# A change to a kernel

A Trainium2 kernel in Tile for eight cores. Each change is traced through the code before it is run; then its result is given, and at the end why.

## The inputs

From the reference program:

~~~python
kernel_name = 'mk_audio_tower_d2_tok_audfeat512_r4_7dc85b'
~~~

The reference program's inputs, by name, type and shape, before any split over the cores:

~~~text
x: bfloat16 [8, 64, 750]
L0_tok_weight: bfloat16 [128, 64, 9]
L0_tok_bias: bfloat16 [128]
L0_attn_Wq: bfloat16 [128, 64]
L0_attn_bq: bfloat16 [64]
L0_attn_Wk: bfloat16 [128, 64]
L0_attn_bk: bfloat16 [64]
L0_attn_Wv: bfloat16 [128, 128]
L0_attn_bv: bfloat16 [128]
L0_attn_gamma: bfloat16 [128]
L0_attn_beta: bfloat16 [128]
L0_ffn_Wr: bfloat16 [128, 8]
L0_ffn_W1: bfloat16 [8, 128, 512]
L0_ffn_b1: bfloat16 [8, 512]
L0_ffn_W2: bfloat16 [8, 512, 128]
L0_ffn_b2: bfloat16 [8, 128]
L1_attn_Wq: bfloat16 [128, 128]
L1_attn_bq: bfloat16 [128]
L1_attn_Wk: bfloat16 [128, 128]
L1_attn_bk: bfloat16 [128]
L1_attn_Wv: bfloat16 [128, 128]
L1_attn_bv: bfloat16 [128]
L1_attn_Wo: bfloat16 [128, 128]
L1_attn_bo: bfloat16 [128]
L1_ffn_Wr: bfloat16 [128, 8]
L1_ffn_br: bfloat16 [8]
L1_ffn_W1: bfloat16 [8, 128, 512]
L1_ffn_b1: bfloat16 [8, 512]
L1_ffn_W2: bfloat16 [8, 512, 128]
L1_ffn_b2: bfloat16 [8, 128]
~~~

## The kernel

This version passes the check below. Lines that stand in the diff are not repeated here, as marked.

~~~python
import numpy as np
import concourse.bass as bass
from concourse import mybir
BF = mybir.dt.bfloat16
F32 = mybir.dt.float32
ACT = mybir.ActivationFunctionType
ALU = mybir.AluOpType
AX = mybir.AxisListType
T = 750
TP = 768
NT = 6
HALF = 375
EPS = 1e-5
# ... lines 14 to 19 stand in the diff
def kernel(tc, ins, outs):
    nc = tc.nc
    out = outs[0]
    V, S, G, PE, SP = nc.vector, nc.scalar, nc.gpsimd, nc.tensor, nc.sync
    with (
        tc.sbuf_pool(name="const", bufs=1) as cp,
        tc.sbuf_pool(name="wts", bufs=1) as wp,
        tc.sbuf_pool(name="act", bufs=1) as ap_,
        tc.sbuf_pool(name="wk", bufs=4) as wk,
        tc.sbuf_pool(name="big", bufs=2) as big,
        tc.sbuf_pool(name="s3", bufs=4) as s3,
        tc.psum_pool(name="pA", bufs=2) as pA,
        tc.psum_pool(name="pB", bufs=2) as pB,
        tc.psum_pool(name="pC", bufs=2) as pC,
    ):
        def psA():
            return pA.tile([128, 1024], F32, name="psA", tag="psA")
        def psB(dt=F32):
            return pB.tile([128, 512 if dt == F32 else 1024], dt, name="psB" if dt == F32 else "psBh", tag="psB")
        def psC(dt=F32):
            return pC.tile([128, 512 if dt == F32 else 1024], dt, name="psC" if dt == F32 else "psCh", tag="psC")
        x_sb = cp.tile([128, 784], BF, name="x_sb")
        wc = cp.tile([128, 576], BF, name="wc")
        V.memset(x_sb[:, 0:4], 0.0)
        V.memset(x_sb[:, 753:784], 0.0)
        SP.dma_start(out=wc[:], in_=ins["L0_tok_weight"].rearrange("o c k -> o (c k)"))
        S.dma_start(out=x_sb[0:64, 4:754], in_=ins["x"][0, :, :])
        SP.dma_start(out=x_sb[64:128, 3:753], in_=ins["x"][0, :, :])
        ones_b = cp.tile([128, 128], BF, name="ones_b")
        zero_b = cp.tile([128, 128], BF, name="zero_b")
        V.memset(ones_b[:], 1.0)
        V.memset(zero_b[:], 0.0)
        ident = cp.tile([128, 128], BF, name="ident")
        maskb = cp.tile([128, 128], BF, name="maskb")
        G.affine_select(out=ident[:], in_=ones_b[:], pattern=[[-1, 128]], compare_op=ALU.is_equal, fill=0.0, base=0, channel_multiplier=1)
        G.affine_select(out=maskb[:], in_=zero_b[:], pattern=[[-1, 128]], compare_op=ALU.is_ge, fill=-1e30, base=0, channel_multiplier=1)
        identf = cp.tile([128, 128], F32, name="identf")
# ... lines 57 to 64 stand in the diff
        e_f = cp.tile([8, 1], F32, name="e_f")
        V.memset(e_f[:], float(np.e))
        onesr = ones_b[0:1, :]
        def row(name, n, eng=SP):
            t = cp.tile([1, n], BF, name="r_" + name)
            eng.dma_start(out=t[:], in_=ins[name].rearrange("(o n) -> o n", o=1))
            return t
        def bcast(name, n, eng=SP):
            t = cp.tile([128, n], BF, name="b_" + name)
            eng.dma_start(out=t[:], in_=ins[name].rearrange("(o n) -> o n", o=1).to_broadcast([128, n]))
            return t
        tokb = row("L0_tok_bias", 128)
        wq0 = wp.tile([128, 64], BF, name="wq0")
        wk0 = wp.tile([128, 64], BF, name="wk0")
        wv0 = wp.tile([128, 128], BF, name="wv0")
        SP.dma_start(out=wk0[:], in_=ins["L0_attn_Wk"][:, :])
        SP.dma_start(out=wq0[:], in_=ins["L0_attn_Wq"][:, :])
        SP.dma_start(out=wv0[:], in_=ins["L0_attn_Wv"][:, :])
        bk0r = row("L0_attn_bk", 64)
        bq0r = row("L0_attn_bq", 64)
        bv0b = bcast("L0_attn_bv", 128)
        gam = bcast("L0_attn_gamma", 128)
        bet = bcast("L0_attn_beta", 128)
        p = np.arange(128)
        sel_np = np.zeros((128, 128), np.float32)
        sel_np[:8] = (p[None, :] % 8 == np.arange(8)[:, None])
        mj_np = (p[:, None] // 8 == np.arange(16)[None, :]).astype(np.float32)
        j = (p // 8).astype(np.float64)
        tab = np.zeros((128, 2 * NITER + 1), np.float64)
        w = 2.0
        tab[:, 0] = -1.0 + j * w / 16
        for i in range(NITER):
            A = w / 16
# ... lines 98 to 109 stand in the diff
            SP.dma_start(out=wr[:], in_=ins[f"L{L}_ffn_Wr"][:, :])
            SP.dma_start(out=b1r[:], in_=ins[f"L{L}_ffn_b1"][:, :])
            return wr, b1r
        def load_w1(L):
            w1 = wp.tile([128, 8, 512], BF, name=f"w1_{L}")
            for h_ in range(4):
                SP.dma_start(out=w1[:, 2 * h_:2 * h_ + 2, :], in_=ins[f"L{L}_ffn_W1"][2 * h_:2 * h_ + 2].rearrange("e d f -> d e f"))
            return w1
        def load_w2(L):
            w2 = wp.tile([128, 8, 4, 128], BF, name=f"w2_{L}")
            for h_ in range(4):
                SP.dma_start(
                    out=w2[:, 2 * h_:2 * h_ + 2], in_=ins[f"L{L}_ffn_W2"][2 * h_:2 * h_ + 2].rearrange("e (p c) d -> p e c d", c=4)
                )
            return w2
        wr_0, b1r_0 = ffn_small(0)
        SP.dma_start(out=cst[:], in_=cst_d[:])
        w1_0 = load_w1(0)
        w2_0 = load_w2(0)
        b2b_0 = wp.tile([128, 8, 128], BF, name="b2b_0")
        SP.dma_start(out=b2b_0[:].rearrange("p e d -> p (e d)"), in_=ins["L0_ffn_b2"].rearrange("(o e) d -> o (e d)", o=1).to_broadcast([128, 1024]))
        wq1 = wp.tile([128, 128], BF, name="wq1")
        wk1 = wp.tile([128, 128], BF, name="wk1")
        wv1 = wp.tile([128, 128], BF, name="wv1")
        wo1 = wp.tile([128, 128], BF, name="wo1")
        SP.dma_start(out=wk1[:], in_=ins["L1_attn_Wk"][:, :])
        SP.dma_start(out=wq1[:], in_=ins["L1_attn_Wq"][:, :])
        SP.dma_start(out=wv1[:], in_=ins["L1_attn_Wv"][:, :])
        SP.dma_start(out=wo1[:], in_=ins["L1_attn_Wo"][:, :])
        bq1r = row("L1_attn_bq", 128)
        bk1r = row("L1_attn_bk", 128)
        bv1b = bcast("L1_attn_bv", 128)
        bo1b = bcast("L1_attn_bo", 128)
        br1b = bcast("L1_ffn_br", 8)
        wr_1, b1r_1 = ffn_small(1)
        b2r_1 = wp.tile([8, 128], BF, name="b2r_1")
        SP.dma_start(out=b2r_1[:], in_=ins["L1_ffn_b2"][:, :])
        w1_1 = load_w1(1)
        w2_1 = load_w2(1)
        wT = cp.tile([128, 5, 128], BF, name="wT")
        wcv = wc[:].rearrange("o (c k) -> o k c", k=9)
        wc2 = cp.tile([128, 9, 64], BF, name="wc2")
        V.tensor_copy(out=wc2[:, 0:4, :], in_=wcv[:, 0:4, :])
        S.copy(out=wc2[:, 4:9, :], in_=wcv[:, 4:9, :])
        pw = psB(BF)
        for k in range(5):
            n = 2 if k < 4 else 1
            PE.transpose(pw[0:64 * n, 128 * k:128 * k + 128], wc2[:, 2 * k:2 * k + n, :].rearrange("o k c -> o (k c)"), ident[:])
        V.tensor_copy(out=wT[:, 0:4, :], in_=pw[:, 0:512].rearrange("p (k o) -> p k o", k=4))
        S.copy(out=wT[0:64, 4, :], in_=pw[0:64, 512:640])
        hp = psA()
        for t in range(NT):
            t0 = 128 * t
            o = hp[:, t * 128:t * 128 + 128]
            for k in range(5):
                kk = 128 if k < 4 else 64
                PE.matmul(o, x_sb[0:kk, t0 + 2 * k:t0 + 2 * k + 128], wT[0:kk, k, :], start=(k == 0), stop=False)
            PE.matmul(o, onesr, tokb[:], start=False, stop=True)
        h = ap_.tile([128, NT, 128], F32, name="h")
        def stats(srcs):
            n = len(srcs)
            st = wk.tile([128, n, 6], F32, name=f"st{n}")
            mv = wk.tile([128, n, 2], F32, name=f"mv{n}")
            for i, s in enumerate(srcs):
# ... lines 174 to 185 stand in the diff
            V.tensor_scalar(ve[:], mv[:, :, 1], EPS, None, ALU.add)
            G.tensor_tensor(out=rs[:], in0=ve[:], in1=pwc[:, 0:1].to_broadcast([128, n]), op=ALU.pow)
            return rs
        def normT(srcs, mv, rs, zb, dstT, c0, use_act=True):
            n = len(srcs)
            if use_act:
                nb = wk.tile([128, n], F32, name=f"nb{n}")
                V.scalar_tensor_tensor(out=nb[:], in0=mv[:, :, 0], scalar=-1.0, in1=rs[:], op0=ALU.mult, op1=ALU.mult)
            pt = psB(BF)
            for i, s in enumerate(srcs):
                if use_act and i % 3 == 2:
                    S.activation(zb[:, i, :], s, ACT.Identity, bias=nb[:, i:i + 1], scale=rs[:, i:i + 1])
                else:
                    V.tensor_scalar(zb[:, i, :], s, mv[:, i, 0:1], rs[:, i:i + 1], ALU.subtract, ALU.mult)
                PE.transpose(pt[:, i * 128:i * 128 + 128], zb[:, i, :], ident[:])
            for a in range(0, n, 3):
                m = min(n, a + 3)
                (S.copy if (use_act and (a // 3) % 2 == 0) else V.tensor_copy)(out=dstT[:, c0 + a * 128:c0 + m * 128], in_=pt[:, a * 128:m * 128])
        zb0 = ap_.tile([128, NT, 128], BF, name="zb0")
# ... lines 205 to 211 stand in the diff
        hb = ap_.tile([128, NT, 128], F32, name="hb")
        G.tensor_tensor(out=zbv[:], in0=zb0[:], in1=bv0b[:, None, :].to_broadcast([128, NT, 128]), op=ALU.add)
        G.tensor_tensor(out=hb[:], in0=h[:], in1=bet[:, None, :].to_broadcast([128, NT, 128]), op=ALU.add)
        def col(r, n, dst):
            pt = psC()
            PE.matmul(pt[0:n, 0:1], r, ones_b[0:1, 0:1], start=True, stop=True)
            V.tensor_copy(out=dst, in_=pt[0:n, 0:1])
        bk0 = cp.tile([64, 1], F32, name="bk0")
        bq0 = cp.tile([64, 1], F32, name="bq0")
        col(bk0r[:], 64, bk0[:])
        col(bq0r[:], 64, bq0[:])
        qT = ap_.tile([64, TP], BF, name="qT")
        kT = ap_.tile([64, TP], BF, name="kT")
        for hh in range(2):
            for (dst, wt, bc, eng) in ((kT, wk0, bk0, V), (qT, wq0, bq0, S)):
                ps = psC()
                PE.matmul(ps[0:64, 0:384], wt[:], z0T[:, 384 * hh:384 * hh + 384], start=True, stop=True)
                if eng is V:
                    V.tensor_scalar(dst[:, 384 * hh:384 * hh + 384], ps[0:64, 0:384], bc[:], None, ALU.add)
                else:
                    S.activation(dst[:, 384 * hh:384 * hh + 384], ps[0:64, 0:384], ACT.Identity, bias=bc[:], scale=1.0)
        v0 = ap_.tile([128, NT, 128], BF, name="v0")
        for hh in range(2):
            ps = psC()
            for i in range(3):
                t = 3 * hh + i
                PE.matmul(ps[:, i * 128:i * 128 + 128], z0T[:, t * 128:t * 128 + 128], wv0[:], start=True, stop=True)
            S.copy(out=v0[:, 3 * hh:3 * hh + 3, :].rearrange("p t d -> p (t d)"), in_=ps[:, 0:384])
        z2T = ap_.tile([128, TP], BF, name="z2T")
        zb2 = ap_.tile([128, NT, 128], BF, name="zb2")
        y = s3.tile([128, NT, 128], F32, name="y", tag="s3")
        t1 = s3.tile([128, NT, 128], F32, name="t1", tag="s3")
        for g in range(2):
            for t in range(3 * g, 3 * g + 3):
                t0 = t * 128
                W = t0 + 128
                ps = psA()
                for c0 in range(0, W, 512):
                    c1 = min(W, c0 + 512)
                    PE.matmul(ps[:, c0:c1], qT[:, t0:t0 + 128], kT[:, c0:c1], start=True, stop=(c1 < W))
                PE.matmul(ps[:, t0:W], ident[:], maskb[:], start=False, stop=True)
                nm = wk.tile([128, 1], F32, name="nm")
                den = wk.tile([128, 1], F32, name="den")
                V.reduce_max(out=nm[:], in_=ps[:, 0:W], axis=AX.X, negate=True)
                pr = wk.tile([128, TP], BF, name="pr", bufs=2)
                S.activation(pr[:, 0:W], ps[:, 0:W], ACT.Exp, bias=nm[:], scale=1.0, accum_out=den[:])
                ptp = psB(BF)
                for kt in range(t + 1):
                    PE.transpose(ptp[:, kt * 128:kt * 128 + 128], pr[:, kt * 128:kt * 128 + 128], ident[:])
                pT = wk.tile([128, TP], BF, name="pT", bufs=2)
                (S.copy if t % 2 else V.tensor_copy)(out=pT[:, 0:W], in_=ptp[:, 0:W])
                po = psC()
                for kt in range(t + 1):
                    PE.matmul(po[:, 0:128], pT[:, kt * 128:kt * 128 + 128], v0[:, kt, :], start=(kt == 0), stop=(kt == t))
                rd = wk.tile([128, 1], F32, name="rd")
                V.reciprocal(out=rd[:], in_=den[:])
# ... lines 268 to 281 stand in the diff
        pt = psC()
        PE.matmul(pt[0:8, 0:1], wsq[:], ones_f[:, 0:1], start=True, stop=True)
        bnd = cp.tile([8, 1], F32, name="bnd")
        V.tensor_scalar(bnd[:], pt[0:8, 0:1], 128.0 * 1.04, 1e-30, ALU.mult, ALU.add)
        def b1cols(b1r, L):
            pt_ = psC(BF)
            b1 = wp.tile([128, 4, 8], F32, name=f"b1_{L}")
            v_ = b1r[:].rearrange("e (p c) -> e c p", c=4)
            for c in range(4):
                PE.transpose(pt_[:, c * 8:c * 8 + 8], v_[:, c, :], ident[0:8, 0:8])
# ... lines 292 to 298 stand in the diff
        ps = psA()
        for hh in range(2):
            PE.matmul(ps[0:8, 512 * hh:512 * hh + HALF], wr_0[:], z2T[:, HALF * hh:HALF * (hh + 1)], start=True, stop=True)
        V.tensor_copy(out=lgT[:, 0:HALF], in_=ps[0:8, 0:HALF])
        S.copy(out=lgT[:, HALF:T], in_=ps[0:8, 512:512 + HALF])
        lgA = s3.tile([8, T + 2], F32, name="lgA", tag="s3")
        with tc.collective(replica_groups=GROUPS, shared_outs=[lgA[:]], sems=1) as cc:
            (s0,) = cc.sems
            cc.remote_dma_broadcast_einops(lgA[:], lgT[:], remote_sem=s0, rearrange="R S n -> S R n")
            cc.wait_inc(s0, 16, acquire=[lgA[:]])
        ms = ap_.tile([8, 2], F32, name="ms")
        nml = ap_.tile([8, 1], F32, name="nml")
        V.reduce_max(out=nml[:], in_=lgT[:, 0:T], axis=AX.X, negate=True)
        V.tensor_scalar(ms[:, 0:1], nml[:], -1.0, None, ALU.mult)
        peT = s3.tile([8, T], F32, name="peT", tag="s3")
# ... lines 314 to 320 stand in the diff
        V.tensor_scalar(tabv[:], tabs, lgR[:, T:T + 1], None, ALU.mult)
        thr = tabv[:, 0:1]
        junk = ap_.tile([128, T], BF, name="junk")
# ... lines 324 to 330 stand in the diff
            kk = wk.tile([128, 1], F32, name="kk")
            j16 = wk.tile([128, 16], F32, name="j16")
            V.tensor_scalar(j16[:], pc[:, 0:16], float(CAP), None, ALU.is_ge, ALU.add, accum_out=kk[:])
            thr_t = wk.tile([128, 1], F32, name="thr")
            V.scalar_tensor_tensor(out=thr_t[:], in0=kk[:], scalar=tabv[:, 1 + i:2 + i], in1=thc[:], op0=ALU.mult, op1=ALU.add)
            thr = thr_t[:]
        thA = ap_.tile([1, 8], F32, name="thA")
        msA = ap_.tile([8, 8, 2], F32, name="msA")
        with tc.collective(replica_groups=GROUPS, shared_outs=[thA[:], msA[:]], sems=2) as cc:
            s0, s1 = cc.sems
            cc.remote_dma_broadcast_einops(msA[:], ms[:], remote_sem=s1, repeat="R e c -> S e R c")
            cc.remote_dma_broadcast_einops(thA[:], thr[0:1, 0:1], remote_sem=s0, repeat="R p c -> S p (R c)")
            cc.wait_inc(s1, 16, acquire=[msA[:]])
            cc.wait_inc(s0, 16, acquire=[thA[:]])
        gm = wk.tile([8, 1], F32, name="gm")
        V.reduce_max(out=gm[:], in_=msA[:, :, 0], axis=AX.X)
        dm = wk.tile([8, 9], F32, name="dm")
        V.tensor_scalar(dm[:, 0:8], msA[:, :, 0], gm[:], None, ALU.subtract)
        V.tensor_scalar(dm[:, 8:9], ms[:, 0:1], gm[:], None, ALU.subtract)
        ex = wk.tile([8, 9], F32, name="ex")
        G.tensor_tensor(out=ex[:], in0=e_f[:, 0:1].to_broadcast([8, 9]), in1=dm[:], op=ALU.pow)
        gs = wk.tile([8, 1], F32, name="gs")
        j8 = wk.tile([8, 8], F32, name="j8")
        V.scalar_tensor_tensor(out=j8[:], in0=ex[:, 0:8], scalar=1.0, in1=msA[:, :, 1], op0=ALU.mult, op1=ALU.mult, accum_out=gs[:])
        V.reciprocal(out=gs[:], in_=gs[:])
        fac = wk.tile([8, 1], F32, name="fac")
        V.tensor_tensor(out=fac[:], in0=gs[:], in1=ex[:, 8:9], op=ALU.mult)
        V.tensor_scalar(peT[:], peT[:], fac[:], None, ALU.mult)
        lgk = ap_.tile([128, NT, 8], F32, name="lgk")
        prk = ap_.tile([128, NT, 8], F32, name="prk")
# ... lines 361 to 373 stand in the diff
        coef = ap_.tile([128, NT, 8], F32, name="coef")
        V.tensor_tensor(out=coef[:], in0=lgk[:], in1=thb[:, None, :].to_broadcast([128, NT, 8]), op=ALU.is_ge)
        V.tensor_tensor(out=coef[:], in0=coef[:], in1=prk[:], op=ALU.mult)
        gT = ap_.tile([128, 8, 4, TP], BF, name="gT")
        oe = big.tile([128, NE, NT, 128], BF, name="oe", tag="big")
        V.memset(oe[96:128, :, 5, :], 0.0)
        def w1_lhs(w1, e, c):
            return w1[:, e, :].rearrange("d (p c) -> d c p", c=4)[:, c, :]
        def w2_f0(e):
            for (ts_, te) in ((0, 4), (4, 6)):
                ps = psB()
                for t in range(ts_, te):
                    n = min(128, T - t * 128)
# ... lines 387 to 398 stand in the diff
                for hh in range(2):
                    PE.matmul(ps[:, 512 * hh:512 * hh + HALF], w1_lhs(w1_0, e, c), z2T[:, HALF * hh:HALF * (hh + 1)], start=True, stop=True)
                S.activation(
                    gT[:, e, c, 0:T].rearrange("p (a b) -> p a b", a=2),
                    ps[:].rearrange("p (a b) -> p a b", a=2)[:, :, 0:HALF], ACT.Gelu, bias=b1_0[:, c, e:e + 1], scale=1.0
                )
# ... lines 405 to 417 stand in the diff
        for t in range(NT):
            o = fa[t // 3][:, (t % 3) * 128:(t % 3) * 128 + 128]
            for e in range(NE):
                PE.matmul(o, diag[:, e, t, :], oe[:, e, t, :], start=(e == 0), stop=(e == NE - 1))
        z3T = ap_.tile([128, TP], BF, name="z3T")
        zb3 = ap_.tile([128, NT, 128], BF, name="zb3")
        for g in range(2):
            V.tensor_tensor(
                out=h[:, 3 * g:3 * g + 3, :], in0=h[:, 3 * g:3 * g + 3, :],
                in1=fa[g][:, 0:384].rearrange("p (t d) -> p t d", t=3), op=ALU.add
# ... lines 428 to 463 stand in the diff
                t = 3 * hh + i
                PE.matmul(ps[:, i * 128:i * 128 + 128], z3T[:, t * 128:t * 128 + 128], wv1[:], start=True, stop=True)
            V.tensor_tensor(
# ... lines 467 to 586 stand in the diff
~~~

## The check

Each version is built for the chip and then run in the instruction-level simulator with its race detector on. The run must end, and the outputs must be finite and agree with the reference within bounds. A version can fail by a data race, a semaphore race, a deadlock, NaN or inf, wrong values, a read of memory that it has not written, or a refusal by the build. The simulator fills memory that was never written with NaN and refuses most reads of bytes that still belong to an earlier tile. Tile gives a tile its slot at its first write; tiles of one tag take their slots in the order in which the code first writes them, while other ready work may be reordered; a deadlock over slots is found when the kernel is built. The race detector takes semaphore waits and drains, with what follows from them, as order. Queue order serves between TensorE's matmuls and transposes, except in the row-tile case below; on another engine it does not order a compute instruction's write after an earlier compute instruction's read, whatever the distance. It also counts as data races, when nothing orders them, two engines on one PSUM bank and 32-partition quadrant, reads included; two matmuls from different row tiles of one tiling mode into one bank and quadrant; and two Pool instructions in which different Q7 cores both read or both write the same 16 partitions, the cores being counted from each operand's start partition. A wait on an engine's compute instruction covers its earlier compute instructions. Most reads of SBUF or PSUM bytes last written under another tensor's name are refused, padding included.

## Change 1, to the kernel above

~~~diff
--- before.py
+++ after.py
@@ -14,6 +14,7 @@
 CAP = 1024
 NE = 8
 NITER = 6
+ALPHA = 0.125
 GROUPS = [list(range(8))]
 def input_shard_spec():
     return {"x": (("core_a", "core_b", "hbm"), None, None)}
@@ -57,8 +58,6 @@
         V.tensor_copy(out=identf[:], in_=ident[:])
         ones_f = cp.tile([128, 128], F32, name="ones_f")
         V.memset(ones_f[:], 1.0)
-        epst = cp.tile([128, 1], F32, name="epst")
-        V.memset(epst[:], EPS)
         pwc = cp.tile([128, 2], F32, name="pwc")
         V.memset(pwc[:, 0:1], -0.5)
         V.memset(pwc[:, 1:2], 0.5)
@@ -98,12 +97,14 @@
             tab[:, 1 + i] = A
             tab[:, 1 + NITER + i] = -A + j * (A / 16 - A)
             w = A
-        cst_np = np.concatenate([sel_np, mj_np, tab.astype(np.float32)], axis=1).astype(np.float32)
+        hm = ((p[:, None] // 16) % 4 == np.arange(4)[None, :]).astype(np.float32)
+        cst_np = np.concatenate([sel_np, mj_np, tab.astype(np.float32), hm], axis=1).astype(np.float32)
         cst_d = nc.inline_tensor(cst_np)
         cst = cp.tile([128, cst_np.shape[1]], F32, name="cst")
         sel = cst[0:8, 0:128]
         mj = cst[:, 128:144]
         tabs = cst[:, 144:144 + 2 * NITER + 1]
+        hmask = cst[:, 145 + 2 * NITER:149 + 2 * NITER]
         def ffn_small(L):
             wr = wp.tile([128, 8], BF, name=f"wr_{L}")
             b1r = wp.tile([8, 512], BF, name=f"b1r_{L}")
@@ -174,12 +175,6 @@
                 V.bn_stats(out=st[:, i, :], in_=s)
                 V.bn_aggr(out=mv[:, i, :], in_=st[:, i, :])
             return mv
-        def rstd_act(mv, n):
-            ln = wk.tile([128, n], F32, name=f"ln{n}")
-            rs = wk.tile([128, n], F32, name=f"rs{n}")
-            S.activation(ln[:], mv[:, :, 1], ACT.Ln, bias=epst[:], scale=1.0)
-            S.activation(rs[:], ln[:], ACT.Exp, scale=-0.5)
-            return rs
         def rstd_pool(mv, n):
             ve = wk.tile([128, n], F32, name=f"ve{n}")
             rs = wk.tile([128, n], F32, name=f"rp{n}")
@@ -205,7 +200,7 @@
         z0T = ap_.tile([128, TP], BF, name="z0T")
         src = [hp[:, t * 128:t * 128 + 128] for t in range(NT)]
         mv = stats(src)
-        rs = rstd_act(mv, NT)
+        rs = rstd_pool(mv, NT)
         normT(src, mv, rs, zb0, z0T, 0)
         S.copy(out=h[:].rearrange("p t d -> p (t d)"), in_=hp[:, 0:768])
         zbv = ap_.tile([128, NT, 128], BF, name="zbv")
@@ -268,14 +263,14 @@
                 V.scalar_tensor_tensor(out=y[:, t, :], in0=po[:, 0:128], scalar=rd[:], in1=zbv[:, t, :], op0=ALU.mult, op1=ALU.add)
             tl = list(range(3 * g, 3 * g + 3))
             mv = stats([y[:, t, :] for t in tl])
-            rs = rstd_act(mv, 3)
+            rs = rstd_pool(mv, 3)
             for i, t in enumerate(tl):
                 V.scalar_tensor_tensor(out=t1[:, t, :], in0=y[:, t, :], scalar=mv[:, i, 0:1], in1=gam[:], op0=ALU.subtract, op1=ALU.mult)
             for i, t in enumerate(tl):
                 V.scalar_tensor_tensor(out=h[:, t, :], in0=t1[:, t, :], scalar=rs[:, i:i + 1], in1=hb[:, t, :], op0=ALU.mult, op1=ALU.add)
             src = [h[:, t, :] for t in tl]
             mv = stats(src)
-            rs = rstd_act(mv, 3)
+            rs = rstd_pool(mv, 3)
             normT(src, mv, rs, zb2[:, 3 * g:3 * g + 3, :], z2T, 384 * g)
         wsq = cp.tile([128, 8], F32, name="wsq")
         V.tensor_tensor(out=wsq[:], in0=wr_0[:], in1=wr_0[:], op=ALU.mult)
@@ -292,7 +287,6 @@
             V.tensor_copy(out=b1[:], in_=pt_[:, 0:32].rearrange("p (c e) -> p c e", c=4))
             return b1
         b1_0 = b1cols(b1r_0, 0)
-        b1_1 = b1cols(b1r_1, 1)
         lgT = s3.tile([8, T + 2], F32, name="lgT", tag="s3")
         G.tensor_tensor(out=lgT[:, T:T + 1], in0=bnd[:], in1=pwc[0:8, 1:2], op=ALU.pow)
         V.memset(lgT[:, T + 1:T + 2], 0.0)
@@ -314,7 +308,7 @@
         S.activation(peT[:], lgT[:, 0:T], ACT.Exp, bias=nml[:], scale=1.0, accum_out=ms[:, 1:2])
         lgR = s3.tile([128, T + 2], F32, name="lgR", tag="s3")
         for (c0, c1) in ((0, 376), (376, 752)):
-            ps = psB()
+            ps = psC()
             PE.matmul(ps[:, 0:c1 - c0], sel, lgA[:, c0:c1], start=True, stop=True)
             V.tensor_copy(out=lgR[:, c0:c1], in_=ps[:, 0:c1 - c0])
         tabv = wk.tile([128, 2 * NITER + 1], F32, name="tabv")
@@ -324,7 +318,7 @@
         for i in range(NITER):
             cnt = wk.tile([128, 1], F32, name="cnt")
             V.tensor_scalar(junk[:], lgR[:, 0:T], thr, None, ALU.is_ge, ALU.add, accum_out=cnt[:])
-            pc = psB()
+            pc = psC()
             PE.matmul(pc[:, 0:16], cnt[:].to_broadcast([128, 128]), mj, start=True, stop=True)
             thc = wk.tile([128, 1], F32, name="thc")
             V.tensor_tensor(out=thc[:], in0=thr, in1=tabv[:, 1 + NITER + i:2 + NITER + i], op=ALU.add)
@@ -361,13 +355,13 @@
         V.memset(lgk[:, 5, :], 0.0)
         V.memset(prk[:, 5, :], 0.0)
         for (srcT, dst) in ((lgT, lgk), (peT, prk)):
-            pt = psB()
+            pt = psC()
             for t in range(NT):
                 n = min(128, T - t * 128)
                 PE.transpose(pt[0:n, t * 8:t * 8 + 8], srcT[:, t * 128:t * 128 + n], identf[0:8, 0:8])
             V.tensor_copy(out=dst[:, 0:5, :], in_=pt[:, 0:40].rearrange("p (t e) -> p t e", t=5))
             V.tensor_copy(out=dst[0:110, 5, :], in_=pt[0:110, 40:48])
-        pt = psB()
+        pt = psC()
         PE.matmul(pt[:, 0:8], ones_f[0:1, :], thA[:], start=True, stop=True)
         thb = wk.tile([128, 8], F32, name="thb")
         V.tensor_copy(out=thb[:], in_=pt[:, 0:8])
@@ -387,12 +381,13 @@
                     for c in range(4):
                         PE.matmul(ps[0:n, (t - ts_) * 128:(t - ts_ + 1) * 128], gT[:, e, c, t * 128:t * 128 + n], w2_0[:, e, c, :], start=(c == 0), stop=(c == 3))
                 m = te - ts_ if te < 6 else 1
-                V.tensor_tensor(
+                EV = G if e < 5 else V
+                EV.tensor_tensor(
                     out=oe[:, e, ts_:ts_ + m, :], in0=ps[:, 0:m * 128].rearrange("p (t d) -> p t d", t=m),
                     in1=b2b_0[:, e:e + 1, :].to_broadcast([128, m, 128]), op=ALU.add
                 )
                 if te == 6:
-                    V.tensor_tensor(out=oe[0:110, e, 5, :], in0=ps[0:110, 128:256], in1=b2b_0[0:110, e, :], op=ALU.add)
+                    EV.tensor_tensor(out=oe[0:110, e, 5, :], in0=ps[0:110, 128:256], in1=b2b_0[0:110, e, :], op=ALU.add)
         for e in range(NE):
             for c in range(4):
                 ps = psA()
@@ -405,13 +400,28 @@
             if e > 0:
                 w2_f0(e - 1)
         w2_f0(NE - 1)
+        onesm = cp.tile([128, 128], BF, name="onesm")
+        V.memset(onesm[:], 1.0 / 128)
+        onesa = cp.tile([128, 128], BF, name="onesa")
+        V.memset(onesa[:], ALPHA)
+        nbe = cp.tile([8, 8, 128], BF, name="nbe")
+        V.tensor_scalar(nbe[:], ident[0:8, 0:8, None].to_broadcast([8, 8, 128]), -1.0 / (128 * ALPHA), None, ALU.mult)
+        for e in range(NE):
+            ps = psC()
+            PE.matmul(ps[:], onesm[:], w1_1[:, e, :], start=True, stop=False)
+            PE.matmul(ps[:], nbe[:, e, :], b1r_1[:], start=False, stop=True)
+            V.tensor_tensor(out=w1_1[:, e, :], in0=w1_1[:, e, :], in1=ps[:], op=ALU.subtract)
+        ps = psC()
+        PE.matmul(ps[:, 0:8], onesa[:], wr_1[:], start=True, stop=True)
+        br1c = cp.tile([128, 8], F32, name="br1c")
+        V.tensor_tensor(out=br1c[:], in0=br1b[:], in1=ps[:, 0:8], op=ALU.subtract)
         fa = [psC(), psC()]
         diag = big.tile([128, NE, NT, 128], BF, name="diag", tag="big")
         for e in range(NE):
             for t in range(NT):
                 d = diag[:, e, t, :]
                 cf = coef[:, t, e:e + 1]
-                if t in (2, 5):
+                if t == 5:
                     G.tensor_scalar(d, ident[:], cf, None, ALU.mult)
                 else:
                     V.tensor_scalar(d, ident[:], cf, None, ALU.mult)
@@ -428,36 +438,30 @@
             )
             src = [h[:, t, :] for t in range(3 * g, 3 * g + 3)]
             mv = stats(src)
-            rs = rstd_act(mv, 3)
+            rs = rstd_pool(mv, 3)
             normT(src, mv, rs, zb3[:, 3 * g:3 * g + 3, :], z3T, 384 * g)
-        wqp = wp.tile([128, 2, 4, 32], BF, name="wqp")
-        wkp = wp.tile([128, 2, 4, 32], BF, name="wkp")
-        bp = cp.tile([1, 2, 2, 4, 32], BF, name="bp")
-        G.memset(wqp[:], 0.0)
-        G.memset(wkp[:], 0.0)
-        G.memset(bp[:], 0.0)
-        G.tensor_copy(out=wqp[:, :, :, 0:16], in_=wq1[:].rearrange("p (g j d) -> p g j d", g=2, j=4))
-        G.tensor_copy(out=wkp[:, :, :, 0:16], in_=wk1[:].rearrange("p (g j d) -> p g j d", g=2, j=4))
-        G.tensor_copy(out=bp[:, 0, :, :, 0:16], in_=bk1r[:].rearrange("p (g j d) -> p g j d", g=2, j=4))
-        G.tensor_copy(out=bp[:, 1, :, :, 0:16], in_=bq1r[:].rearrange("p (g j d) -> p g j d", g=2, j=4))
-        bqk = cp.tile([128, 4], F32, name="bqk")
-        pt = psC()
-        for i in range(4):
-            PE.matmul(pt[:, i:i + 1], bp[0:1, i // 2, i % 2, :, :].rearrange("p j d -> p (j d)"), ones_b[0:1, 0:1], start=True, stop=True)
-        V.tensor_copy(out=bqk[:], in_=pt[:, 0:4])
-        q1 = ap_.tile([128, 2, TP], BF, name="q1")
-        k1 = ap_.tile([128, 2, TP], BF, name="k1")
+        def col128(r):
+            pt_ = psC()
+            PE.matmul(pt_[:, 0:1], r, ones_b[0:1, 0:1], start=True, stop=True)
+            c_ = cp.tile([128, 1], F32, name="bc1", bufs=2)
+            V.tensor_copy(out=c_[:], in_=pt_[:, 0:1])
+            return c_
+        bq1 = col128(bq1r[:])
+        bk1 = col128(bk1r[:])
+        q1 = ap_.tile([128, TP], BF, name="q1")
+        k1 = ap_.tile([128, TP], BF, name="k1")
+        kz = ap_.tile([128, 4, TP], BF, name="kz")
         v1 = ap_.tile([128, NT, 128], BF, name="v1")
-        def proj1(g):
-            for (dst, wt, i, eng) in ((k1, wkp, 0, V), (q1, wqp, 2, V)):
-                ps_ = psA()
-                for hh in range(2):
-                    PE.matmul(ps_[:, 512 * hh:512 * hh + 384], wt[:, g].rearrange("p j d -> p (j d)"), z3T[:, 384 * hh:384 * hh + 384], start=True, stop=True)
-                V.tensor_scalar(
-                    dst[:, g, :].rearrange("p (a b) -> p a b", a=2),
-                    ps_[:].rearrange("p (a b) -> p a b", a=2)[:, :, 0:384], bqk[:, i + g:i + g + 1], None, ALU.add
-                )
-        proj1(0)
+        for hh in range(2):
+            c0, c1 = 384 * hh, 384 * hh + 384
+            ps = psC()
+            PE.matmul(ps[:, 0:384], wk1[:], z3T[:, c0:c1], start=True, stop=True)
+            V.tensor_scalar(k1[:, c0:c1], ps[:, 0:384], bk1[:], None, ALU.add)
+            ps = psB()
+            PE.matmul(ps[:, 0:384], wq1[:], z3T[:, c0:c1], start=True, stop=True)
+            S.activation(q1[:, c0:c1], ps[:, 0:384], ACT.Identity, bias=bq1[:], scale=1.0)
+            for i in range(4):
+                V.tensor_scalar(kz[:, i, c0:c1], k1[:, c0:c1], hmask[:, i:i + 1], None, ALU.mult)
         for hh in range(2):
             ps = psB()
             for i in range(3):
@@ -467,120 +471,101 @@
                 out=v1[:, 3 * hh:3 * hh + 3, :], in0=ps[:, 0:384].rearrange("p (t d) -> p t d", t=3),
                 in1=bv1b[:, None, :].to_broadcast([128, 3, 128]), op=ALU.add
             )
-        proj1(1)
         G.tensor_tensor(out=h[:], in0=h[:], in1=bo1b[:, None, :].to_broadcast([128, NT, 128]), op=ALU.add)
-        o1 = ap_.tile([128, NT, 128], BF, name="o1")
-        o1T = ap_.tile([128, TP], BF, name="o1T")
+        msk = ap_.tile([128, NT, 8], F32, name="msk")
+        res = ap_.tile([128, NT, 128], BF, name="res")
         z4T = ap_.tile([128, TP], BF, name="z4T")
-        zb4 = ap_.tile([128, NT, 128], BF, name="zb4")
-        msk = ap_.tile([128, NT, 8], F32, name="msk")
-        mT = ap_.tile([8, TP], BF, name="mT")
-        res = ap_.tile([128, NT, 128], BF, name="res")
         every = [ap_.tile([128, 8, 128], BF, name=f"every{t}") for t in range(NT)]
-        def attn1_half(hh):
-            q0 = 384 * hh
-            qn = 384 if hh == 0 else 366
-            for pr_ in range(4):
-                g, jb = pr_ // 2, 2 * (pr_ % 2)
-                sg = big.tile([128, NT, 2, 384], BF, name="sg", tag="big")
+        sgs = {}
+        def attn_units(t, kts):
+            if kts[0] == 0:
+                sgs[t] = big.tile([128, NT, 8, 128], BF, name="sg", tag="big")
+            sg = sgs[t]
+            for kt in kts:
+                kn = min(128, T - kt * 128)
+                ps_ = psA()
+                for i in range(4):
+                    for b in range(2):
+                        PE.matmul(
+                            ps_[0:kn, b * 512 + i * 128:b * 512 + i * 128 + 128], kz[64 * b:64 * b + 64, i, kt * 128:kt * 128 + kn],
+                            q1[64 * b:64 * b + 64, t * 128:t * 128 + 128], start=True, stop=True, tile_position=(64 * b, 0)
+                        )
+                S.activation(sg[0:kn, kt].rearrange("p h q -> p (h q)"), ps_[0:kn, :], ACT.Sigmoid, scale=0.25)
+        def post(t):
+            sg = sgs.pop(t)
+            po = psC()
+            for hd in range(8):
                 for kt in range(NT):
                     kn = min(128, T - kt * 128)
-                    ps_ = psA()
-                    for i in range(2):
-                        b = 32 * (jb + i)
-                        PE.matmul(
-                            ps_[0:kn, 512 * i:512 * i + qn], k1[b:b + 32, g, kt * 128:kt * 128 + kn], q1[b:b + 32, g, q0:q0 + qn],
-                            start=True, stop=True, tile_position=(b, 0)
-                        )
-                    S.activation(
-                        sg[0:kn, kt, :, 0:qn], ps_[0:kn, :].rearrange("p (a b) -> p a b", a=2)[:, :, 0:qn], ACT.Sigmoid, scale=0.25
+                    PE.matmul(po[:, hd * 16:hd * 16 + 16], sg[0:kn, kt, hd, :], v1[0:kn, kt, hd * 16:hd * 16 + 16], start=(kt == 0), stop=(kt == NT - 1))
+            o1 = wk.tile([128, 128], BF, name="o1", bufs=2)
+            V.tensor_copy(out=o1[:], in_=po[:, 0:128])
+            pt_ = psC(BF)
+            PE.transpose(pt_[:, 0:128], o1[:], ident[:])
+            o1T = wk.tile([128, 128], BF, name="o1T", bufs=2)
+            V.tensor_copy(out=o1T[:], in_=pt_[:, 0:128])
+            ps_ = psC()
+            PE.matmul(ps_[:, 0:128], o1T[:], wo1[:], start=True, stop=True)
+            ht = h[:, t, :]
+            V.tensor_tensor(out=ht, in0=ht, in1=ps_[:, 0:128], op=ALU.add)
+            mv_ = stats([ht])
+            rs_ = rstd_pool(mv_, 1)
+            zb = wk.tile([128, 128], BF, name="zb4", bufs=2)
+            V.tensor_scalar(zb[:], ht, mv_[:, 0, 0:1], rs_[:, 0:1], ALU.subtract, ALU.mult)
+            pt_ = psC(BF)
+            PE.transpose(pt_[:, 0:128], zb[:], ident[:])
+            zt = z4T[:, t * 128:t * 128 + 128]
+            V.tensor_scalar(zt, pt_[:, 0:128], ALPHA, None, ALU.add)
+            pl = psC()
+            PE.matmul(pl[:, 0:8], zt, wr_1[:], start=True, stop=True)
+            lg = wk.tile([128, 8], F32, name="lg")
+            V.tensor_tensor(out=lg[:], in0=pl[:, 0:8], in1=br1c[:], op=ALU.add)
+            mx = wk.tile([128, 1], F32, name="mx")
+            V.reduce_max(out=mx[:], in_=lg[:], axis=AX.X)
+            mk = msk[:, t, :]
+            V.tensor_scalar(mk, lg[:], mx[:], None, ALU.is_equal)
+            pm = psC()
+            PE.transpose(pm[0:8, 0:128], mk, identf[:])
+            mT = wk.tile([8, 128], BF, name="mT")
+            V.tensor_copy(out=mT[:], in_=pm[0:8, 0:128])
+            pb = psC()
+            PE.matmul(pb[:, 0:128], mT[:], b2r_1[:], start=True, stop=True)
+            V.tensor_tensor(out=ht, in0=ht, in1=pb[:, 0:128], op=ALU.add)
+        def ffn1(t, cc):
+            t0 = t * 128
+            ht = h[:, t, :]
+            last = t == NT - 1
+            for e in range(NE):
+                ps_ = psB()
+                for c in range(4):
+                    PE.matmul(ps_[:, c * 128:c * 128 + 128], w1_lhs(w1_1, e, c), z4T[:, t0:t0 + 128], start=True, stop=True)
+                o = gT[:, e, :, t0:t0 + 128]
+                iv = ps_[:].rearrange("p (c q) -> p c q", c=4)
+                if e % 4 == 1 or (last and e % 2):
+                    S.activation(o, iv, ACT.Relu)
+                else:
+                    V.tensor_scalar(o, iv, 0.0, None, ALU.max)
+            for eh in range(2):
+                ps_ = psC()
+                for e in range(4 * eh, 4 * eh + 4):
+                    for c in range(4):
+                        PE.matmul(ps_[:, (e % 4) * 128:(e % 4) * 128 + 128], gT[:, e, c, t0:t0 + 128], w2_1[:, e, c, :], start=(c == 0), stop=(c == 3))
+                for e in range(4 * eh, 4 * eh + 4):
+                    V.scalar_tensor_tensor(
+                        out=(ht if e < NE - 1 else res[:, t, :]), in0=ps_[:, (e % 4) * 128:(e % 4) * 128 + 128], scalar=msk[:, t, e:e + 1],
+                        in1=ht, op0=ALU.mult, op1=ALU.add
                     )
-                po = psB()
-                for jj in range(3):
-                    n = min(128, qn - jj * 128)
-                    for i in range(2):
-                        hd = 2 * pr_ + i
-                        for kt in range(NT):
-                            kn = min(128, T - kt * 128)
-                            PE.matmul(
-                                po[0:n, (jj * 2 + i) * 16:(jj * 2 + i) * 16 + 16], sg[0:kn, kt, i, jj * 128:jj * 128 + n],
-                                v1[0:kn, kt, hd * 16:hd * 16 + 16], start=(kt == 0), stop=(kt == NT - 1)
-                            )
-                m = 3 if hh == 0 else 2
-                V.tensor_copy(out=o1[:, 3 * hh:3 * hh + m, pr_ * 32:pr_ * 32 + 32], in_=po[:, 0:m * 32].rearrange("p (t d) -> p t d", t=m))
-                if hh == 1:
-                    V.tensor_copy(out=o1[0:110, 5, pr_ * 32:pr_ * 32 + 32], in_=po[0:110, 64:96])
-        V.memset(o1[96:128, 5, :], 0.0)
-        def post_half(hh):
-            pt_ = psC(BF)
-            for i in range(3):
-                PE.transpose(pt_[:, i * 128:i * 128 + 128], o1[:, 3 * hh + i, :], ident[:])
-            V.tensor_copy(out=o1T[:, 384 * hh:384 * hh + 384], in_=pt_[:, 0:384])
-            ps_ = psC()
-            for i in range(3):
-                t = 3 * hh + i
-                PE.matmul(ps_[:, i * 128:i * 128 + 128], o1T[:, t * 128:t * 128 + 128], wo1[:], start=True, stop=True)
-            hv = h[:, 3 * hh:3 * hh + 3, :]
-            V.tensor_tensor(out=hv, in0=hv, in1=ps_[:, 0:384].rearrange("p (t d) -> p t d", t=3), op=ALU.add)
-            src_ = [h[:, t, :] for t in range(3 * hh, 3 * hh + 3)]
-            mv_ = stats(src_)
-            rs_ = rstd_pool(mv_, 3)
-            normT(src_, mv_, rs_, zb4[:, 3 * hh:3 * hh + 3, :], z4T, 384 * hh, use_act=False)
-            pl = psC()
-            for i in range(3):
-                t = 3 * hh + i
-                PE.matmul(pl[:, i * 8:i * 8 + 8], z4T[:, t * 128:t * 128 + 128], wr_1[:], start=True, stop=True)
-            lg = wk.tile([128, 3, 8], F32, name="lg")
-            V.tensor_tensor(out=lg[:], in0=pl[:, 0:24].rearrange("p (t e) -> p t e", t=3), in1=br1b[:, None, :].to_broadcast([128, 3, 8]), op=ALU.add)
-            mx = wk.tile([128, 3], F32, name="mx")
-            V.reduce_max(out=mx[:], in_=lg[:], axis=AX.X)
-            mk = msk[:, 3 * hh:3 * hh + 3, :]
-            V.tensor_tensor(out=mk, in0=lg[:], in1=mx[:, :, None].to_broadcast([128, 3, 8]), op=ALU.is_equal)
-            pm = psC()
-            for i in range(3):
-                PE.transpose(pm[0:8, i * 128:i * 128 + 128], msk[:, 3 * hh + i, :], identf[:])
-            V.tensor_copy(out=mT[:, 384 * hh:384 * hh + 384], in_=pm[0:8, 0:384])
-            pb = psC()
-            for i in range(3):
-                t = 3 * hh + i
-                PE.matmul(pb[:, i * 128:i * 128 + 128], mT[:, t * 128:t * 128 + 128], b2r_1[:], start=True, stop=True)
-            V.tensor_tensor(out=hv, in0=hv, in1=pb[:, 0:384].rearrange("p (t d) -> p t d", t=3), op=ALU.add)
-        def ffn1_w1(hh, act_share):
-            q0 = 384 * hh
-            qn = 384 if hh == 0 else 366
-            for e in range(NE):
-                for c in range(4):
-                    ps_ = psC() if hh == 0 else psB()
-                    PE.matmul(ps_[:, 0:qn], w1_lhs(w1_1, e, c), z4T[:, q0:q0 + qn], start=True, stop=True)
-                    o = gT[:, e, c, q0:q0 + qn]
-                    if (e * 4 + c) % 4 < act_share:
-                        S.activation(o, ps_[:, 0:qn], ACT.Relu, bias=b1_1[:, c, e:e + 1], scale=1.0)
-                    else:
-                        V.tensor_scalar(o, ps_[:, 0:qn], b1_1[:, c, e:e + 1], 0.0, ALU.add, ALU.max)
-        def ffn1_w2(t):
-            n = min(128, T - t * 128)
-            ps_ = psA()
-            for e in range(NE):
-                for c in range(4):
-                    PE.matmul(ps_[0:n, e * 128:e * 128 + 128], gT[:, e, c, t * 128:t * 128 + n], w2_1[:, e, c, :], start=(c == 0), stop=(c == 3))
-            for e in range(NE):
-                V.scalar_tensor_tensor(
-                    out=(h if e < NE - 1 else res)[0:n, t, :], in0=ps_[0:n, e * 128:e * 128 + 128], scalar=msk[0:n, t, e:e + 1],
-                    in1=h[0:n, t, :], op0=ALU.mult, op1=ALU.add
-                )
-            with tc.collective(replica_groups=GROUPS, shared_outs=[every[t][:]], sems=1) as cc:
-                (s_,) = cc.sems
-                cc.remote_dma_broadcast_einops(every[t][:], res[:, t, :], remote_sem=s_, repeat="R p f -> S p R f")
-                cc.wait_inc(s_, 16, acquire=[every[t][:]])
-            SP.dma_start(out=out[:, t * 128:t * 128 + n, :].rearrange("r p d -> p r d"), in_=every[t][0:n, :, :])
-        V.memset(res[96:128, 5, :], 0.0)
-        attn1_half(0)
-        post_half(0)
-        attn1_half(1)
-        ffn1_w1(0, 0)
-        post_half(1)
-        for t in range(3):
-            ffn1_w2(t)
-        ffn1_w1(1, 4)
-        for t in range(3, 6):
-            ffn1_w2(t)
+            n = min(128, T - t0)
+            cc.remote_dma_broadcast_einops(every[t][:], res[:, t, :], remote_sem=cc.sems[t], repeat="R p f -> S p R f")
+            cc.wait_inc(cc.sems[t], 16, acquire=[every[t][:]])
+            SP.dma_start(out=out[:, t0:t0 + n, :].rearrange("r p d -> p r d"), in_=every[t][0:n, :, :])
+        with tc.collective(replica_groups=GROUPS, shared_outs=[x_[:] for x_ in every], sems=NT) as cc:
+            for t in range(NT):
+                attn_units(t, [0, 1])
+                if t:
+                    post(t - 1)
+                attn_units(t, [2, 3, 4, 5])
+                if t:
+                    ffn1(t - 1, cc)
+            post(NT - 1)
+            ffn1(NT - 1, cc)
~~~

### Trace

**1. Diff walk.**
- Constants: `ALPHA` added, `epst` removed, `hm` appended to the `cst` table, and `hmask` slices it.
- `rstd_act` removed; four callers now use `rstd_pool` (GpSimd pow).
- `b1_1` removed.
- Several `psB()` become `psC()`: the `lgR` build, the threshold counts, `lgk`/`prk`, `thb`.
- `w2_f0`: the evacuation of `ps` into `oe` goes to `EV = G if e < 5 else V`.
- New block: `onesm`, `onesa`, `nbe`, in-place rewrite of `w1_1`, and `br1c`.
- `diag`: only t == 5 stays on GpSimd.
- Layer 1 projections: the padded `wqp`/`wkp`/`bp` go; `col128`, `q1`, `k1`, `kz` come in.
- Attention is per query tile: `sg` (tag "big"), psA with two row tiles, `post` on psC, `ffn1` on psB and psC, and one collective with six semaphores.

**2. Table columns.** `sel` takes 0:128, `mj` 128:144, `tabs` 144:157 (NITER = 6 gives 13 columns). `hmask` is `145 + 12 : 149 + 12` = 157:161. The array is 128 + 16 + 13 + 4 = 161 wide, and the tile takes `cst_np.shape[1]`. The slice is exact, and `SP.dma_start(out=cst[:], in_=cst_d[:])` fills it.

**3. Removed names.** Are `epst`, `rstd_act` or `b1_1` still read? Every printed call of `rstd_act` is replaced. The old reader of `b1_1` was `ffn1_w1`, which is gone. `rstd_pool` reads `mv` and `pwc`, both SBUF; `ve` is written by `V.tensor_scalar(ve[:], mv[:, :, 1], EPS, ...)` first. GpSimd has no PSUM operand there.

**4. psB to psC.** Both pools have two one-bank slots. In the threshold loop each trip writes `pc`, reads it for `kk`, and drops it; trips 0, 1 and 5 take alternating slots with no third live tile. `lgR` has two pieces, each copied out at once. PSUM totals 2×2 + 2 + 2 = 8 banks, unchanged.

**5. The evacuation in `w2_f0`.** Quoted lines:
`ps = psB()`
`EV = G if e < 5 else V`
`EV.tensor_tensor(out=oe[:, e, ts_:ts_ + m, :], in0=ps[:, 0:m * 128].rearrange("p (t d) -> p t d", t=m), in1=b2b_0[...], op=ALU.add)`

Which memory does `in0` live in? `psB` returns `pB.tile(...)`, and `pB` is `tc.psum_pool(name="pB", bufs=2)`. The tile is the target of `PE.matmul(ps[0:n, ...], gT..., w2_0..., ...)`, so it must be PSUM.

Which engine reads it? `G` is `nc.gpsimd`. First call: the expert loop reaches e = 1 and calls `w2_f0(0)`; there e = 0 < 5, so `EV` is GpSimd. For (0, 4): m = 4, `in0` is `ps[:, 0:512]`, a full PSUM bank. For (4, 6): m = 1, `ps[:, 0:128]`, then `EV.tensor_tensor(out=oe[0:110, e, 5, :], in0=ps[0:110, 128:256], ...)`, again PSUM. A middle trip, e = 4, is the same; e = 5 to 7 uses VectorE, which may read PSUM. So five experts with three instructions each give 15 GpSimd instructions with a PSUM operand.

The Trainium skill's page "PSUM — Partial Sum Buffer" states that GpSimd has no PSUM read or write port and that a GpSimd operation with a PSUM operand fails the back end's verifier. `EV` names the engine explicitly rather than `nc.any`, so no routing rescues it. The operand is illegal on every schedule.

**6. Other GpSimd operands.** `G.tensor_scalar(d, ident[:], cf, ...)` uses SBUF only. `G.tensor_tensor(out=h[:], in0=h[:], in1=bo1b...)` is SBUF. The pow calls are SBUF. Only the `EV` lines touch PSUM.

**7. The weight fold.** Does the shift keep values? `onesm` gives the mean over d of W1; `nbe[:, e, :]` selects row e of `b1r_1` times -1/(128·ALPHA). The rewritten weight is W1 - mean + b1/(128·ALPHA). With input z + ALPHA, where z sums to zero over 128 features, the product is z·W1 + b1: the centred part cancels ALPHA, and 128·ALPHA·b1/(128·ALPHA) is b1. The router subtracts ALPHA·Σwr through `br1c`. This is exact before bf16 rounding, whose size cannot be settled on paper.

**8. Head masking.** Head 4b + i sits on partitions 64b + 16i onward. `hm` is one where (p // 16) % 4 == i, so contracting 64 rows of `kz` against `q1` keeps just that head. Score column b·512 + i·128 becomes `sg` head index 4b + i, which matches `sg[0:kn, kt, hd, :]` and the `hd * 16` columns of `v1`.

**9. Row tiles and banks.** Matmuls at `tile_position=(64 * b, 0)` alternate between two row tiles. Could they meet in one bank? b = 0 writes columns 0:512 (first bank) and b = 1 writes 512:1024 (second bank) of the psA tile. The offset `b * 512` separates them.

**10. Slots of "big".** `oe`, `diag` and each `sg` are 8·6·128·2 = 12288 bytes. At t = 1, `sg` 0 is live while `sg` 1 is first written: two slots, two tiles. `sg` 2 first needs a slot after `post(1 - 1)` has read `sg` 0. The `sg` slots never need a third.

**11. Padding reads and bc1.** At kt = 5, `sg` is written on 110 rows and read as `sg[0:kn, ...]` with kn = 110. `res[:, t, :]` is now written on all 128 rows at e = 7, before its broadcast, so the dropped memset is not missed. `bc1` has bufs=2 for `bq1` and `bk1`, so both can stay live.

**12. psC around `fa`.** The `w1_1` and `br1c` tiles are read out before `fa` is first written; no other psC tile appears until both `fa` tiles are consumed by the adds into `h`. `col128` follows. No cycle shows.

**13. Forecast.** The only certain fault is step 5: GpSimd reading the psB tile for experts 0 to 4. It does not depend on schedule and is met while building, before any value is computed. Numerical drift from the ALPHA fold is merely possible and would come later. The version is expected to be refused by the build for the GpSimd access to PSUM.

Verdict before the run: the build refuses it (chance of passing: 3 in 100).

### Result

The version was refused by the build.

~~~text
ValueError: I-773 (InstTensorTensor): ins[0], tensor 'psB_756', is in PSUM, which the Pool engine (nc.gpsimd) cannot read or write, and the compiler refuses it. Issue this instruction on nc.vector or nc.scalar, or give it a tensor in SBUF
~~~

## Why change 1 failed

Another version passed the same check. Against the failing version:

~~~diff
--- before.py
+++ after.py
@@ -381,7 +381,7 @@
                     for c in range(4):
                         PE.matmul(ps[0:n, (t - ts_) * 128:(t - ts_ + 1) * 128], gT[:, e, c, t * 128:t * 128 + n], w2_0[:, e, c, :], start=(c == 0), stop=(c == 3))
                 m = te - ts_ if te < 6 else 1
-                EV = G if e < 5 else V
+                EV = V
                 EV.tensor_tensor(
                     out=oe[:, e, ts_:ts_ + m, :], in0=ps[:, 0:m * 128].rearrange("p (t d) -> p t d", t=m),
                     in1=b2b_0[:, e:e + 1, :].to_broadcast([128, m, 128]), op=ALU.add
@@ -421,7 +421,7 @@
             for t in range(NT):
                 d = diag[:, e, t, :]
                 cf = coef[:, t, e:e + 1]
-                if t == 5:
+                if t in (2, 5):
                     G.tensor_scalar(d, ident[:], cf, None, ALU.mult)
                 else:
                     V.tensor_scalar(d, ident[:], cf, None, ALU.mult)
~~~

The rule comes from a skill page and the message alike: the Pool engine has no path to PSUM. `psB()` returns a tile of `tc.psum_pool(name="pB", bufs=2)`, and `PE.matmul(ps[0:n, ...])` fills it. Change 1 then sets `EV = G if e < 5 else V`, with `G` being `nc.gpsimd`, so `EV.tensor_tensor(... in0=ps[:, 0:m * 128]...)` gives GpSimd a PSUM input.

`w2_f0(e)` issues three such instructions: one per range `(0, 4)` and `(4, 6)`, plus the `te == 6` line reading `ps[0:110, 128:256]`. Experts 0 to 4 make 15 illegal instructions. The builder stops at I-773, whose `ins[0]` is `psB_756`. That this is the first of the 15 is likely; the message gives only the instruction number and the tile. Engine and memory are both fixed in the code, so no schedule matters.

In the earlier passing kernel the same two additions were written `V.tensor_tensor`, and VectorE may read PSUM. The output `oe` and the bias `b2b_0` are SBUF tiles and legal on either engine.

The repair line `EV = V` sends all 24 evacuations (three for each of eight experts) to VectorE. It cures the fault, since no Pool instruction of `w2_f0` then has a PSUM operand.

On a chip. The build refuses this version, so no program exists and nothing reaches a chip.

The trace in hindsight. The forecast was right. Step 5 decided it: it followed `ps` back to `psum_pool`, tied `G` to `nc.gpsimd`, and counted 15 instructions, which recounts as five experts times three. The passing version also puts the `diag` split back to `t in (2, 5)`, which has only SBUF operands and no part in this fault; it keeps the remaining changes of change 1, so its pass settles for the check the doubts of steps 7, 9, 10 and 12: the ALPHA fold stays within the bounds, the two row tiles use separate banks, and the "big" and psC slots build without a deadlock. The drift called "merely possible" in step 13 is not seen there. No verdict rested on left-out lines.

To carry over. When a change moves an elementwise instruction to GpSimd to balance load, trace every tensor operand to the pool that allocated it; one operand from a PSUM pool makes the instruction illegal, even if only some loop trips choose that engine.
